# Attention prologue and rope split: per-half semaphores for the GpSimd adds and copies, and a new place for the second square-root pass on ScalarE

A Trainium2 kernel in raw Bass, reviewed for correctness before it was run.

## The reference

~~~python
import numpy as np
import jax
import jax.numpy as jnp
def _softmax(x, axis=-1):
    return jax.nn.softmax(x, axis=axis)
def _gelu(x):
    return jax.nn.gelu(x, approximate=True)
def _silu(x):
    return jax.nn.silu(x)
def _sigmoid(x):
    return jax.nn.sigmoid(x)
def _layernorm(x, axis=-1, eps=1e-05):
    m = jnp.mean(x, axis=axis, keepdims=True)
    v = jnp.var(x, axis=axis, keepdims=True)
    return (x - m) / jnp.sqrt(v + eps)
def _scatter_add(tgt, idx, src, axis=0):
    return tgt.at[idx].add(src)
def _segment_sum(src, seg, n):
    return jax.ops.segment_sum(src, seg, n)
kernel_name = 'mk_xattn_ffn_d1_seqx_r8_006601'
def setup_inputs(seed: int=0):
    np.random.seed(seed)
    _w = jnp.asarray
    def _rec_inputs():
        import jax
        import jax.numpy as jnp
        _rk = jax.random.key(seed)
        x = 7.22e-05 + 1 * jax.random.normal(jax.random.fold_in(_rk, 1), (16, 128, 256), jnp.float32)
        _lenS = 128 - jax.random.randint(jax.random.fold_in(_rk, 7), (16,), 0, max(1, 128 // 4) + 1, jnp.int32)
        _lenS2 = 128 - jax.random.randint(jax.random.fold_in(_rk, 8), (16,), 0, max(1, 128 // 4) + 1, jnp.int32)
        _ctx_1024P = jax.random.normal(jax.random.fold_in(_rk, 11), (16, 16, 128), jnp.float32)
        _ctx_1024c = jax.random.dirichlet(jax.random.fold_in(_rk, 511), 0.3 * jnp.ones((16,), jnp.float32), (16, 128))
        _ctx_1024t = jnp.einsum('bsk,bkd->bsd', _ctx_1024c, _ctx_1024P)
        _ctx_1024t = _ctx_1024t * jax.lax.rsqrt(jnp.mean(jnp.square(_ctx_1024t)) + 1e-12) * 0.953939
        ctx_1024 = -1.39393e-06 + 0.999914 * (_ctx_1024t + 0.3 * jax.random.normal(jax.random.fold_in(_rk, 611), (16, 128, 128), jnp.float32))
        fside_BxSx2_0 = jax.random.uniform(jax.random.fold_in(_rk, 12), (16, 128, 2), jnp.float32, 0.0, 0.999707)
        return (x, ctx_1024, fside_BxSx2_0)
    x, ctx_1024, fside_BxSx2_0 = _rec_inputs()
    def _L0_xattn_setup():
        import jax, jax.numpy as jnp
        import numpy as np
        DIM = 256
        CTX_DIM = 128
        N_HEADS = 32
        HEAD_DIM = DIM // N_HEADS
        POS_DIM = 2
        B, N, CTXN = (2, 256, 256)
        ROPE_BASE = 10000.0
        def apply_axial_rope(x, pos):
            b, n, h, d = x.shape
            p = pos.shape[-1]
            dpa = d // p
            half = dpa // 2
            freqs = ROPE_BASE ** (-jnp.arange(half, dtype=x.dtype) / half)
            ang = pos[..., :, None] * freqs
            cos = jnp.cos(ang)[:, :, None, :, :]
            sin = jnp.sin(ang)[:, :, None, :, :]
            xr = x.reshape(b, n, h, p, half, 2)
            x1, x2 = (xr[..., 0], xr[..., 1])
            out = jnp.stack([x1 * cos - x2 * sin, x1 * sin + x2 * cos], axis=-1)
            return out.reshape(b, n, h, d)
        key = jax.random.key(seed)
        ks = jax.random.split(key, 8)
        x = jax.random.normal(ks[0], (B, N, DIM), jnp.float32)
        ctx = jax.random.normal(ks[1], (B, CTXN, CTX_DIM), jnp.float32)
        pos_map = jax.random.uniform(ks[2], (B, N, POS_DIM), jnp.float32)
        ctx_pos_map = jax.random.uniform(ks[3], (B, CTXN, POS_DIM), jnp.float32)
        Wq = jax.random.normal(ks[4], (DIM, DIM), jnp.float32) / np.sqrt(DIM)
        Wkv = jax.random.normal(ks[5], (CTX_DIM, 2 * DIM), jnp.float32) / np.sqrt(CTX_DIM)
        Wout = jax.random.normal(ks[6], (DIM, DIM), jnp.float32) / np.sqrt(DIM)
        bout = jnp.zeros((DIM,), jnp.float32)
        return {'x': x, 'ctx': ctx, 'pos_map': pos_map, 'ctx_pos_map': ctx_pos_map, 'Wq': Wq, 'Wkv': Wkv, 'Wout': Wout, 'bout': bout}
    _L0_xattn_all = _L0_xattn_setup()
    _L0_xattn_in = {k: v for k, v in _L0_xattn_all.items() if k in ('Wq', 'Wkv', 'Wout', 'bout')}
    del _L0_xattn_all
    def _L0_ffn_setup():
        import jax, jax.numpy as jnp
        import numpy as np
        B, S, H = (1, 128, 256)
        I = 176
        E = 32
        K = 6
        G = 8
        TG = 3
        NSH = 2
        SCALE = 16.0
        C = 48
        def _moe_forward(x3, gate_w, w_gate_up, w_down, ws_gate_up, ws_down):
            b, s, h = x3.shape
            x = x3.reshape(-1, h)
            T = x.shape[0]
            logits = x @ gate_w.T
            grouped = logits.reshape(T, G, E // G)
            group_scores = jnp.max(grouped, axis=-1)
            _, group_idx = jax.lax.top_k(group_scores, TG)
            group_keep = jnp.zeros((T, G), bool).at[jnp.arange(T)[:, None], group_idx].set(True)
            masked = jnp.where(group_keep[..., None], grouped, 0.0)
            scores = masked.reshape(T, E)
            probs = jax.nn.softmax(scores.astype(jnp.float32), axis=-1)
            topk_w, topk_idx = jax.lax.top_k(probs, K)
            topk_w = topk_w * SCALE
            flat_e = topk_idx.reshape(-1)
            tok_idx = jnp.repeat(jnp.arange(T), K)
            oh = jax.nn.one_hot(flat_e, E, dtype=jnp.int32)
            pos = jnp.take_along_axis(jnp.cumsum(oh, axis=0) - 1, flat_e[:, None], axis=1)[:, 0]
            valid = pos < C
            slot = jnp.where(valid, flat_e * C + pos, E * C)
            buf = jnp.zeros((E * C + 1, h), x.dtype).at[slot].set(x[tok_idx])
            xb = buf[:E * C].reshape(E, C, h)
            gu = jnp.einsum('ech,ehf->ecf', xb, w_gate_up)
            g, u = jnp.split(gu, 2, axis=-1)
            act = jax.nn.silu(g) * u
            yb = jnp.einsum('eci,eih->ech', act, w_down)
            yflat = jnp.concatenate([yb.reshape(E * C, h), jnp.zeros((1, h), yb.dtype)], axis=0)
            y_pairs = yflat[slot].reshape(T, K, h)
            out = jnp.einsum('tk,tkh->th', topk_w.astype(x.dtype), y_pairs)
            gu_s = x @ ws_gate_up
            gs, us = jnp.split(gu_s, 2, axis=-1)
            out = out + jax.nn.silu(gs) * us @ ws_down
            return out.reshape(b, s, h)
        key = jax.random.key(seed)
        ks = jax.random.split(key, 6)
        s = 0.02
        return {'hidden_states': jax.random.normal(ks[0], (B, S, H), jnp.float32), 'gate_w': jax.random.normal(ks[1], (E, H), jnp.float32) * s, 'w_gate_up': jax.random.normal(ks[2], (E, H, 2 * I), jnp.float32) * s, 'w_down': jax.random.normal(ks[3], (E, I, H), jnp.float32) * s, 'ws_gate_up': jax.random.normal(ks[4], (H, 2 * I * NSH), jnp.float32) * s, 'ws_down': jax.random.normal(ks[5], (I * NSH, H), jnp.float32) * s}
    _L0_ffn_all = _L0_ffn_setup()
    _L0_ffn_in = {k: v for k, v in _L0_ffn_all.items() if k in ('gate_w', 'w_gate_up', 'w_down', 'ws_gate_up', 'ws_down')}
    del _L0_ffn_all
    return {'x': x, 'ctx_1024': ctx_1024, 'fside_BxSx2_0': fside_BxSx2_0, 'L0_xattn_Wq': _L0_xattn_in['Wq'], 'L0_xattn_Wkv': _L0_xattn_in['Wkv'], 'L0_xattn_Wout': _L0_xattn_in['Wout'], 'L0_xattn_bout': _L0_xattn_in['bout'], 'L0_ffn_gate_w': _L0_ffn_in['gate_w'], 'L0_ffn_w_gate_up': _L0_ffn_in['w_gate_up'], 'L0_ffn_w_down': _L0_ffn_in['w_down'], 'L0_ffn_ws_gate_up': _L0_ffn_in['ws_gate_up'], 'L0_ffn_ws_down': _L0_ffn_in['ws_down']}
def reference(x, ctx_1024, fside_BxSx2_0, L0_xattn_Wq, L0_xattn_Wkv, L0_xattn_Wout, L0_xattn_bout, L0_ffn_gate_w, L0_ffn_w_gate_up, L0_ffn_w_down, L0_ffn_ws_gate_up, L0_ffn_ws_down):
    import jax
    import jax.numpy as jnp
    def _L0_xattn_ref(x, ctx, pos_map, ctx_pos_map, Wq, Wkv, Wout, bout):
        import jax, jax.numpy as jnp
        import numpy as np
        DIM = 256
        CTX_DIM = 128
        N_HEADS = 32
        HEAD_DIM = DIM // N_HEADS
        POS_DIM = 2
        B, N, CTXN = (2, 256, 256)
        ROPE_BASE = 10000.0
        def apply_axial_rope(x, pos):
            b, n, h, d = x.shape
            p = pos.shape[-1]
            dpa = d // p
            half = dpa // 2
            freqs = ROPE_BASE ** (-jnp.arange(half, dtype=x.dtype) / half)
            ang = pos[..., :, None] * freqs
            cos = jnp.cos(ang)[:, :, None, :, :]
            sin = jnp.sin(ang)[:, :, None, :, :]
            xr = x.reshape(b, n, h, p, half, 2)
            x1, x2 = (xr[..., 0], xr[..., 1])
            out = jnp.stack([x1 * cos - x2 * sin, x1 * sin + x2 * cos], axis=-1)
            return out.reshape(b, n, h, d)
        b, n, _ = x.shape
        ctx_n = ctx.shape[1]
        q = (x @ Wq).reshape(b, n, N_HEADS, HEAD_DIM)
        k, v = jnp.split(ctx @ Wkv, 2, axis=-1)
        k = k.reshape(b, ctx_n, N_HEADS, HEAD_DIM)
        v = v.reshape(b, ctx_n, N_HEADS, HEAD_DIM)
        q = apply_axial_rope(q, pos_map)
        k = apply_axial_rope(k, ctx_pos_map)
        scale = 1.0 / np.sqrt(HEAD_DIM).astype(np.float32)
        logits = jnp.einsum('bqhd,bkhd->bhqk', q, k) * scale
        w = jax.nn.softmax(logits, axis=-1)
        attn = jnp.einsum('bhqk,bkhd->bqhd', w, v)
        attn = attn.reshape(b, n, N_HEADS * HEAD_DIM)
        return attn @ Wout + bout
    def _L0_ffn_ref(hidden_states, gate_w, w_gate_up, w_down, ws_gate_up, ws_down):
        import jax, jax.numpy as jnp
        import numpy as np
        B, S, H = (1, 128, 256)
        I = 176
        E = 32
        K = 6
        G = 8
        TG = 3
        NSH = 2
        SCALE = 16.0
        C = 48
        def _moe_forward(x3, gate_w, w_gate_up, w_down, ws_gate_up, ws_down):
            b, s, h = x3.shape
            x = x3.reshape(-1, h)
            T = x.shape[0]
            logits = x @ gate_w.T
            grouped = logits.reshape(T, G, E // G)
            group_scores = jnp.max(grouped, axis=-1)
            _, group_idx = jax.lax.top_k(group_scores, TG)
            group_keep = jnp.zeros((T, G), bool).at[jnp.arange(T)[:, None], group_idx].set(True)
            masked = jnp.where(group_keep[..., None], grouped, 0.0)
            scores = masked.reshape(T, E)
            probs = jax.nn.softmax(scores.astype(jnp.float32), axis=-1)
            topk_w, topk_idx = jax.lax.top_k(probs, K)
            topk_w = topk_w * SCALE
            flat_e = topk_idx.reshape(-1)
            tok_idx = jnp.repeat(jnp.arange(T), K)
            oh = jax.nn.one_hot(flat_e, E, dtype=jnp.int32)
            pos = jnp.take_along_axis(jnp.cumsum(oh, axis=0) - 1, flat_e[:, None], axis=1)[:, 0]
            valid = pos < C
            slot = jnp.where(valid, flat_e * C + pos, E * C)
            buf = jnp.zeros((E * C + 1, h), x.dtype).at[slot].set(x[tok_idx])
            xb = buf[:E * C].reshape(E, C, h)
            gu = jnp.einsum('ech,ehf->ecf', xb, w_gate_up)
            g, u = jnp.split(gu, 2, axis=-1)
            act = jax.nn.silu(g) * u
            yb = jnp.einsum('eci,eih->ech', act, w_down)
            yflat = jnp.concatenate([yb.reshape(E * C, h), jnp.zeros((1, h), yb.dtype)], axis=0)
            y_pairs = yflat[slot].reshape(T, K, h)
            out = jnp.einsum('tk,tkh->th', topk_w.astype(x.dtype), y_pairs)
            gu_s = x @ ws_gate_up
            gs, us = jnp.split(gu_s, 2, axis=-1)
            out = out + jax.nn.silu(gs) * us @ ws_down
            return out.reshape(b, s, h)
        return _moe_forward(hidden_states, gate_w, w_gate_up, w_down, ws_gate_up, ws_down)
    x = x + _L0_xattn_ref(_layernorm(x, axis=-1), ctx_1024, fside_BxSx2_0, fside_BxSx2_0, L0_xattn_Wq, L0_xattn_Wkv, L0_xattn_Wout, L0_xattn_bout)
    x = x + _L0_ffn_ref(_layernorm(x, axis=-1), L0_ffn_gate_w, L0_ffn_w_gate_up, L0_ffn_w_down, L0_ffn_ws_gate_up, L0_ffn_ws_down)
    return x
_drawn_inputs = setup_inputs
def setup_inputs(seed=0):
    import zlib
    import numpy as np
    out = dict(_drawn_inputs(seed))
    spreads = {'L0_xattn_bout': (0.0, 0.1)}
    factors = {'L0_ffn_gate_w': 3.912,
     'L0_ffn_w_gate_up': 2.972,
     'L0_ffn_w_down': 2.91,
     'L0_ffn_ws_gate_up': 3.235,
     'L0_ffn_ws_down': 3.263}
    for name, (base, spread) in spreads.items():
        noise = np.random.default_rng([zlib.crc32(name.encode()), seed]).standard_normal(out[name].shape)
        drawn = base * np.exp(spread * noise) if base else spread * noise
        out[name] = jnp.asarray(drawn.astype(out[name].dtype))
    for name, factor in factors.items():
        out[name] = (out[name] * factor).astype(out[name].dtype)
    return out
~~~

## The kernel before

This version passed the check below.

Parts that the change does not touch are left out, as marked.

~~~python
from contextlib import ExitStack
import numpy as np
import concourse.bass as bass
from concourse import mybir
ALU = mybir.AluOpType
ACT = mybir.ActivationFunctionType
AX = mybir.AxisListType
F32 = mybir.dt.float32
F16 = mybir.dt.float16
U32 = mybir.dt.uint32
P = 128
NB, D, DC = 16, 256, 128
NH, HD = 32, 8
QUADS, SLOT = NH // 4, 32
DK = D // P
MAXROW = 3 * HD
SCALE = float(1.0 / np.sqrt(np.float32(HD)))
EPS = 1e-5
TWO_PI = 6.283185
BIG = 12582912.0
NE, INNER, TOPK, CAP = 32, 176, 6, 48
GROUPS, TOPG = 8, 3
SHARED = 2 * INNER
ROUTE_SCALE = 16.0
RESIDENT, LOT = 20, 2
IH = INNER // 2
T = NB * P
NPAIR, LANE = NE // 2, 64
COUNT_ACT = 4
class Batch:
    def __init__(self, half, par):
        self.half, self.par = half + par // 2, par % 2
        self.n = 2 * self.half + self.par
    def __add__(self, k):
        return Batch(self.half, self.par + k) if k >= 0 or self.par + k >= 0 else Batch(self.half - 1, self.par + k + 2)
def at_least(eng, sem, count):
    if not isinstance(count, int) or count > 0:
        eng.wait_ge(sem, count)
def build(nc, x, ctx_in, pos, wq, wkv, wout, bout, gate_w, w_gu, w_dn, ws_gu, ws_dn, out):
    with ExitStack() as es:
        def keep(name, shape, dt=F32):
            return es.enter_context(nc.sbuf_tensor(name, shape, dt))
        def sem(name):
            return es.enter_context(nc.semaphore(name))
        X = keep("X", [P, NB, D])
        identf = keep("identf", [P, P])
        st2 = keep("st2", [P, NB, 6])
        ring = Ring(nc, keep, sem, w_gu, w_dn)
        ahead = Ahead(nc, keep, sem, gate_w, ws_gu, ws_dn)
        attention(nc, sem, X, identf, st2, ring, ahead, x, ctx_in, pos, wq, wkv, wout, bout)
        mixture(nc, sem, X, identf, st2, ring, ahead, out)
class Ring:
    def __init__(self, nc, keep, sem, w_gu, w_dn):
        self.gu = keep("ring_gu", [P, RESIDENT, DK, 2 * INNER])
        self.dn = keep("ring_dn", [IH, RESIDENT, 2, D])
        self.lot_in = [sem(f"lot_in{n}") for n in range(RESIDENT // LOT)]
        self.w_gu = w_gu.rearrange("e (c p) f -> p e c f", p=P)
        self.w_dn = w_dn.rearrange("e (p m) n -> p e m n", m=2)
    def load(self, eng, lot):
        e, place = lot * LOT, lot % len(self.lot_in)
        a = place * LOT
        for k in range(LOT):
            eng.dma_start(self.gu[:, a + k, :, :], self.w_gu[:, e + k]).then_inc(self.lot_in[place], 16)
        eng.dma_start(self.dn[:, a:a + LOT, :, :], self.w_dn[:, e:e + LOT]).then_inc(self.lot_in[place], 16)
    LOADS = 16 * (LOT + 1)
class Ahead:
    def __init__(self, nc, keep, sem, gate_w, ws_gu, ws_dn):
        self.gw = keep("gw", [NE, D])
        self.WSG = keep("WSG", [P, DK, 2 * SHARED])
        self.WSD = keep("WSD", [P, 3, D])
        self.zero = keep("zero", [P, D])
        self.gw_in, self.w2_in, self.zero_ok = sem("gw_in"), sem("w2_in"), sem("zero_ok")
        self.sources = gate_w, ws_gu, ws_dn
    def load(self, eng, part):
        gate_w, ws_gu, ws_dn = self.sources
        if part < DK:
            eng.dma_start(self.WSG[:, part, :], ws_gu[part * P:part * P + P]).then_inc(self.w2_in, 16)
        if part == DK:
            eng.dma_start(self.WSD[:, 0:2, :], ws_dn[0:2 * P].rearrange("(c p) n -> p c n", p=P)).then_inc(self.w2_in, 16)
        if part == DK + 1:
            eng.dma_start(self.WSD[0:SHARED - 2 * P, 2, :], ws_dn[2 * P:SHARED]).then_inc(self.w2_in, 16)
            eng.dma_start(self.gw[:, :], gate_w).then_inc(self.gw_in, 16)
    PARTS = DK + 2
def attention(nc, sem, X, identf, st2, ring, ahead, x, ctx_in, pos, wq, wkv, wout, bout):
    with ExitStack() as es:
        def sb(name, shape, dt=F32):
            return es.enter_context(nc.sbuf_tensor(name, shape, dt))
        POS = sb("POS", [P, NB, 2])
        WQ = sb("WQ", [P, DK, D])
        WKV = sb("WKV", [P, 2 * D])
        WO = sb("WO", [P, DK, D])
        BO = sb("BO", [P, D])
        identh = sb("identh", [P, P], F16)
        CT = [sb(f"CT{i}", [P, DC]) for i in range(2)]
        xn = sb("xn", [P, D])
        xcT = [sb(f"xcT{i}", [P, 3, P]) for i in range(2)]
        t1 = sb("t1", [P, 2 * D])
        t2 = sb("t2", [P, 2 * D])
        rot = sb("rot", [P, 2 * D])
        tokst = [sb(f"tokst{i}", [P, 2, NH, SLOT], F16) for i in range(2)]
        qst = [sb(f"qst{i}", [P, QUADS, P], F16) for i in range(2)]
        kT = sb("kT", [P, QUADS, P], F16)
        kz = [sb(f"kz{i}", [P, 4, QUADS, P], F16) for i in range(2)]
        V = [sb(f"V{i}", [P, NH, SLOT]) for i in range(2)]
        mx = [sb(f"mx{i}", [P, 4, 2], F16) for i in range(2)]
        mxs = [sb(f"mxs{i}", [8, P], F16) for i in range(2)]
        pw = [sb(f"pw{i}", [P, 4 * P]) for i in range(2)]
        OT = [sb(f"OT{i}", [P, 4, P]) for i in range(2)]
        rec = sb("rec", [P, 2, NH // 2])
        attn = sb("attn", [P, D])
        attnT = sb("attnT", [P, DK, P])
        st1 = sb("st1", [P, NB, 6])
        mv1 = sb("mv1", [P, NB, 2])
        rs1 = sb("rs1", [P, NB, 1])
        nb1 = sb("nb1", [P, NB, 1])
        ang = sb("ang", [P, 2, NB, 2, 2])
        turns = sb("turns", [P, 2, NB, 2, 2])
        RC = sb("RC", [P, NB, 4, 2])
        RS = sb("RS", [P, NB, 4, 2])
        bank = [es.enter_context(nc.psum_tensor(f"bank{i}", [P, 512], F32)) for i in range(8)]
        SB, STB, OB, M0, M1 = bank[0:2], bank[2:4], bank[4:6], bank[6], bank[7]
        x_in = [sem(f"x_in{i}") for i in range(4)]
        pos_in, w_in, bo_in = sem("pos_in"), sem("w_in"), sem("bo_in")
        ctx_in_s = [sem(f"ctx_in{i}") for i in range(2)]
        consts, consts2, kz_zero = sem("consts"), sem("consts2"), sem("kz_zero")
        stat1, mv1_ok, std1, rs1_ok = sem("stat1"), sem("mv1_ok"), sem("std1"), sem("rs1_ok")
        turn_s, sin_s, rope_tab = sem("turn_s"), sem("sin_s"), sem("rope_tab")
        xn_ok, x_biased = sem("xn_ok"), sem("x_biased")
        xcT_mm, xcT_ok = sem("xcT_mm"), sem("xcT_ok")
        qk_mm, rope_ok, rot_ok, hi_ok, tokst_ok = sem("qk_mm"), sem("rope_ok"), sem("rot_ok"), sem("hi_ok"), sem("tokst_ok")
        qstT_mm, kstT_mm, qst_ok, kT_ok = sem("qstT_mm"), sem("kstT_mm"), sem("qst_ok"), sem("kT_ok")
        kz_in = [sem(f"kz_in{i}") for i in range(2)]
        v_mm, v_ok = sem("v_mm"), sem("v_ok")
        s_mm, max_ok, mxT_mm, mxs_ok = sem("s_mm"), sem("max_ok"), sem("mxT_mm"), sem("mxs_ok")
        mr_in = [sem(f"mr_in{i}") for i in range(2)]
        st_mm, exp_ok, pv_mm, OT_ok = sem("st_mm"), sem("exp_ok"), sem("pv_mm"), sem("OT_ok")
        ob_mm, rec_ok, attn_ok = sem("ob_mm"), sem("rec_ok"), sem("attn_ok")
        attnT_mm, attnT_ok, wo_mm, x1_ok, st2_ok = (sem(n) for n in ("attnT_mm", "attnT_ok", "wo_mm", "x1_ok", "st2_ok"))
        xr = x.rearrange("b p d -> p b d")
        def periods(eng, period):
            for n in range(-3, 2):
                period(Batch(n // 2, n % 2))
            with eng.Fori(0, 5) as i:
                for u in range(2):
                    period(Batch(i, 2 + u))
            for n in range(12, NB + 1):
                period(Batch(n // 2, n % 2))
        def inside(b, lo=0, hi=NB - 1):
            return not isinstance(b.n, int) or lo <= b.n <= hi
        block = es.enter_context(nc.Block())
        @block.sync
        def _(sp):
            sp.dma_start(POS[:, :, :], pos.rearrange("b p a -> p b a")).then_inc(pos_in, 16)
            for c in range(4):
                sp.dma_start(X[:, 4 * c:4 * c + 4, :], xr[:, 4 * c:4 * c + 4, :]).then_inc(x_in[c], 16)
                if c == 0:
                    sp.dma_start(CT[0][:, :], ctx_in[0]).then_inc(ctx_in_s[0], 16)
                    sp.dma_start(WQ[:, :, :], wq.rearrange("(c p) n -> p c n", p=P)).then_inc(w_in, 16)
                    sp.dma_start(WKV[:, :], wkv).then_inc(w_in, 16)
                    sp.dma_start(WO[:, :, :], wout.rearrange("(c p) n -> p c n", p=P)).then_inc(w_in, 16)
                    sp.dma_start(BO[:, :], bout.rearrange("(a n) -> a n", a=1).broadcast_to([P, D])).then_inc(bo_in, 16)
            sp.wait_ge(kz_zero, 2)
            def period(b):
                m1, m4 = b + 1, b + 4
                if inside(m1):
                    if isinstance(b.n, int) and b.n < 1:
                        sp.wait_ge(kT_ok, m1.n + 1)
                    else:
                        sp.wait_ge(exp_ok, QUADS * b.n)
                    for j in range(4):
                        sp.dma_start(kz[m1.par][32 * j:32 * j + 32, j, :, :],
                                     kT[32 * j:32 * j + 32, :, :]).then_inc(kz_in[m1.par], 16)
                for g in (1, 3, 5, 7):
                    who, half = (b, (g + 3) // 2) if g < 5 else (m1, (g - 5) // 2)
                    if inside(who):
                        k = 4 * who.n + half
                        sp.wait_ge(mxs_ok, k + 1)
                        sp.dma_start(qst[who.par][MAXROW:P:SLOT, 2 * half:2 * half + 2, :],
                                     mxs[half % 2][:, :]).then_inc(mr_in[half % 2], 16)
                    if g == 1 and inside(m4):
                        at_least(sp, xcT_mm, m4.n - 1)
                        sp.wait_ge(consts, 2)
                        sp.dma_start(CT[m4.par][:, :], ctx_in[m4.n]).then_inc(ctx_in_s[m4.par], 16)
            periods(sp, period)
        @block.gpsimd
        def _(pool):
            pool.memset(identf[:, :], 0.0).then_inc(consts, 1)
            pool.memset(identh[:, :], 0.0).then_inc(consts, 1)
            pool.wait_ge(consts, 2)
            for m in (identf, identh):
                pool.affine_select(out=m[:, :], in_=m[:, :], compare_op=ALU.not_equal, fill=1.0, base=0,
                                   pattern=[[-1, P]], channel_multiplier=1).then_inc(consts2, 1)
            for i in range(2):
                pool.memset(tokst[i][:, :, :, MAXROW:SLOT], 0.0).then_inc(consts2, 1)
            pool.wait_ge(consts2, 4)
            for i in range(2):
                pool.memset(tokst[i][:, 1, :, MAXROW:MAXROW + 1], 1.0).then_inc(consts2, 1)
            for i in range(2):
                pool.memset(V[i][:, :, HD + 1:SLOT], 0.0).then_inc(consts, 1)
                pool.memset(V[i][:, :, HD:HD + 1], 1.0).then_inc(consts, 1)
            pool.memset(ahead.zero[:, :], 0.0).then_inc(ahead.zero_ok, 1)
            def split(m):
                at_least(pool, rope_ok, m.n + 1)
                at_least(pool, tokst_ok, 2 * m.n)
                for k, w in enumerate((1, 0)):
                    part = slice(w * D, w * D + D)
                    pool.tensor_tensor(rot[:, part], t1[:, part], t2[:, part], ALU.add).then_inc(rot_ok, 1)
                for k, w in enumerate((1, 0)):
                    pool.wait_ge(consts2, 6)
                    at_least(pool, rot_ok, 2 * m.n + 1 + k)
                    hi = tokst[m.par][:, w, :, 0:HD]
                    r = rot[:, w * D:w * D + D].rearrange("p (h d) -> p h d", d=HD)
                    pool.tensor_copy(hi, r).then_inc(hi_ok, 1)
                    pool.wait_ge(consts2, 6)
                    at_least(pool, hi_ok, 2 * m.n + 1 + k)
                    a = (2 - w) * HD
                    pool.tensor_tensor(tokst[m.par][:, w, :, a:a + HD], r, hi, ALU.subtract)
                    a = (1 + w) * HD
                    pool.tensor_copy(tokst[m.par][:, w, :, a:a + HD], hi).then_inc(tokst_ok, 1)
            def add_bias(m):
                at_least(pool, xn_ok, m.n + 1)
                pool.tensor_tensor(X[:, m.n, :], X[:, m.n, :], BO[:, :], ALU.add).then_inc(x_biased, 1)
            pool.wait_ge(bo_in, 16)
            def period(b):
                if inside(b + 3):
                    add_bias(b + 3)
                    split(b + 3)
            periods(pool, period)
        @block.scalar
        def _(act):
            act.wait_ge(turn_s, 5)
            act.activation(ang[:, :, :, :, :], turns[:, :, :, :, :], ACT.Sin, scale=TWO_PI).then_inc(sin_s, 1)
            def std(a, e, k):
                act.wait_ge(mv1_ok, 2 * k + 2)
                act.activation(rs1[:, a:e, 0], nb1[:, a:e, 0], ACT.Sqrt).then_inc(std1, 1)
            std(0, 4, 0)
            def norm(m):
                act.wait_ge(rs1_ok, 2 if isinstance(m.n, int) and m.n < 4 else 4)
                at_least(act, xcT_mm, m.n)
                act.activation(xn[:, :], X[:, m.n, :], ACT.Identity, bias=nb1[:, m.n, :],
                               scale=rs1[:, m.n, :]).then_inc(xn_ok, 1)
            def evac_xcT(m):
                at_least(act, xcT_mm, m.n + 1)
                at_least(act, v_mm, m.n - 1)
                act.copy(xcT[m.par][:, :, :], M1[:, 0:3 * P].rearrange("p (c t) -> p c t", c=3)).then_inc(xcT_ok, 1)
            norm(Batch(0, 0))
            std(4, NB, 1)
            def period(b):
                m1, m2, m3, m4, o = b + 1, b + 2, b + 3, b + 4, b + -1
                for g in range(QUADS):
                    if inside(b):
                        act.wait_ge(st_mm, QUADS * b.n + g + 1)
                        at_least(act, pv_mm, QUADS * b.n + g - 1)
                        act.activation(pw[g % 2][:, :], STB[g % 2][:, :], ACT.Exp, scale=SCALE).then_inc(exp_ok, 1)
                    if g == 0 and inside(m1):
                        at_least(act, v_mm, m1.n + 1)
                        at_least(act, pv_mm, QUADS * b.n)
                        act.copy(V[m1.par][:, :, 0:HD], M0[:, 0:D].rearrange("p (h d) -> p h d", d=HD)).then_inc(v_ok, 1)
                    if g == 0 and inside(m3):
                        evac_xcT(m3)
                    if g == 1 and inside(m1):
                            at_least(act, qstT_mm, m1.n + 1)
                            at_least(act, st_mm, QUADS * b.n)
                            act.copy(qst[m1.par][:, :, :], M0[:, :].bitcast(F16).rearrange("p (q t) -> p q t", q=QUADS)).then_inc(qst_ok, 1)
                    if g == 2 and inside(o):
                        evac_OT(o, 1)
                    if g == 3 and inside(m4):
                        norm(m4)
                    if g in (3, 6) and isinstance(b.n, int) and b.n < 2:
                        ring.load(act, 2 * (b.n + 3) + g // 6)
                    if g in (3, 6) and isinstance(b.n, int) and 12 <= b.n < 12 + ahead.PARTS // 2:
                        ahead.load(act, 2 * (b.n - 12) + g // 6)
                    if g == 5 and inside(b):
                        evac_OT(b, 0)
                    if g == 5 and inside(o):
                        act.wait_ge(attnT_mm, o.n + 1)
                        at_least(act, wo_mm, o.n)
                        act.copy(attnT[:, :, :], M0[:, D:2 * D].rearrange("p (c t) -> p c t", c=DK)).then_inc(attnT_ok, 1)
                    if g == 6 and inside(m2):
                        at_least(act, kstT_mm, m2.n + 1)
                        if inside(m1):
                            act.wait_ge(kz_in[m1.par], 64 * (m1.half + 1))
                        act.copy(kT[:, :, :], M1[:, :].bitcast(F16).rearrange("p (q t) -> p q t", q=QUADS)).then_inc(kT_ok, 1)
            def evac_OT(m, half):
                act.wait_ge(pv_mm, QUADS * m.n + 4 * half + 4)
                at_least(act, ob_mm, 2 * m.n + half - 1)
                act.copy(OT[half][:, :, :], OB[half][:, :].rearrange("p (q t) -> p q t", q=4)).then_inc(OT_ok, 1)
            periods(act, period)
        @block.vector
        def _(dve):
            freq = [float(np.float32(10000.0) ** np.float32(-f / 2)) for f in range(2)]
            dve.wait_ge(pos_in, 16)
            for f in range(2):
                for c in range(2):
                    dve.tensor_scalar(turns[:, c, :, :, f], POS[:, :, :], freq[f] / (2 * np.pi), 0.25 * c,
                                      ALU.mult, ALU.add).then_inc(turn_s, 1)
            dve.wait_ge(turn_s, 4)
            dve.tensor_scalar(ang[:, :, :, :, :], turns[:, :, :, :, :], BIG, BIG, ALU.add, ALU.subtract).then_inc(rope_tab, 1)
            dve.wait_ge(rope_tab, 1)
            dve.tensor_tensor(turns[:, :, :, :, :], turns[:, :, :, :, :], ang[:, :, :, :, :], ALU.subtract).then_inc(turn_s, 1)
            def statistics(a, e, k):
                for j in range(a, e):
                    if j % 4 == 0:
                        dve.wait_ge(x_in[j // 4], 16)
                    dve.bn_stats(st1[:, j, :], X[:, j, :]).then_inc(stat1, 1)
                for j in range(a, e):
                    dve.wait_ge(stat1, j + 1)
                    ins = dve.bn_aggr(mv1[:, j, :], st1[:, j, :])
                ins.then_inc(mv1_ok, 1)
                dve.wait_ge(mv1_ok, 2 * k + 1)
                dve.tensor_scalar(nb1[:, a:e, 0], mv1[:, a:e, 1], EPS, None, ALU.add).then_inc(mv1_ok, 1)
                if k == 0:
                    dve.wait_ge(sin_s, 1)
                    sin = ang[:, 0].rearrange("p b a f -> p b (a f)")
                    cos = ang[:, 1].rearrange("p b a f -> p b (a f)")
                    for r in range(2):
                        dve.tensor_copy(RC[:, :, :, r], cos)
                        dve.tensor_scalar(RS[:, :, :, r], sin, -1.0 if r == 0 else 1.0, None, ALU.mult).then_inc(rope_tab, 1)
                dve.wait_ge(std1, k + 1)
                dve.reciprocal(rs1[:, a:e, 0], rs1[:, a:e, 0]).then_inc(rs1_ok, 1)
                dve.wait_ge(rs1_ok, 2 * k + 1)
                dve.scalar_tensor_tensor(out=nb1[:, a:e, 0], in0=mv1[:, a:e, 0], scalar=-1.0, in1=rs1[:, a:e, 0],
                                         op0=ALU.mult, op1=ALU.mult).then_inc(rs1_ok, 1)
            statistics(0, 4, 0)
            for i in range(2):
                dve.memset(kz[i][:, :, :, :], 0.0).then_inc(kz_zero, 1)
            statistics(4, NB, 1)
            dve.wait_ge(rope_tab, 3)
            def rope_cos(m):
                at_least(dve, qk_mm, m.n + 1)
                at_least(dve, rot_ok, 2 * m.n)
                o1 = t1[:, :].rearrange("p (x a) -> p x a", a=8)
                rc = RC[:, m.n].rearrange("p a r -> p (a r)").unsqueeze(1).broadcast_to([P, 2 * NH, 8])
                dve.tensor_tensor(o1, M1[:, :].rearrange("p (x a) -> p x a", a=8), rc, ALU.mult)
            def rope_sin(m):
                qk = M1[:, :].rearrange("p (x a r) -> p x a r", a=4, r=2)
                o2 = t2[:, :].rearrange("p (x a r) -> p x a r", a=4, r=2)
                for r in range(2):
                    rs = RS[:, m.n, :, r].unsqueeze(1).broadcast_to([P, 2 * NH, 4])
                    ins = dve.tensor_tensor(o2[:, :, :, r], qk[:, :, :, 1 - r], rs, ALU.mult)
                ins.then_inc(rope_ok, 1)
            def row_max(m, u):
                dve.wait_ge(s_mm, QUADS * m.n + u + 1)
                if not (isinstance(m.n, int) and 4 * m.n + u // 2 < 2):
                    dve.wait_ge(mxT_mm, 4 * m.n + u // 2 - 1)
                dve.tensor_reduce(mx[u // 2 % 2][:, :, u % 2], SB[u % 2][:, :].rearrange("p (j t) -> p j t", j=4),
                                  axis=AX.X, op=ALU.max, negate=True).then_inc(max_ok, 1)
            def evac_max(m, half):
                k = 4 * m.n + half
                dve.wait_ge(mxT_mm, k + 1)
                at_least(dve, mr_in[half % 2], 16 * (2 * m.n + half // 2))
                dve.tensor_copy(mxs[half % 2][:, :], SB[1][0:8, 0:P // 2].bitcast(F16)).then_inc(mxs_ok, 1)
            def normalise(m, half):
                at_least(dve, ob_mm, 2 * m.n + half + 1)
                ob = OB[half][:, :].rearrange("p (h s) -> p h s", s=SLOT)
                at_least(dve, attn_ok, 2 * m.n + half)
                dve.reciprocal(rec[:, half, :], ob[:, :, HD]).then_inc(rec_ok, 1)
                at_least(dve, attnT_mm, m.n)
                dve.wait_ge(rec_ok, 2 * m.n + half + 1)
                dve.tensor_tensor(attn[:, half * P:half * P + P].rearrange("p (h d) -> p h d", d=HD), ob[:, :, 0:HD],
                                  rec[:, half, :].unsqueeze(2).broadcast_to([P, NH // 2, HD]), ALU.mult).then_inc(attn_ok, 1)
            def period(b):
                m1, m3, o = b + 1, b + 3, b + -1
                for g in range(QUADS):
                    if g == 7 and inside(o):
                        dve.wait_ge(wo_mm, o.n + 1)
                        dve.wait_ge(x_biased, o.n + 1)
                        dve.tensor_tensor(X[:, o.n, :], M0[:, 0:D], X[:, o.n, :], ALU.add).then_inc(x1_ok, 1)
                    if g % 2 == 1:
                        who, half = (b, (g + 3) // 2) if g < 5 else (m1, (g - 5) // 2)
                        if inside(who):
                            evac_max(who, half)
                    who, u = (b, g + 5) if g < 3 else (m1, g - 3)
                    if inside(who):
                        row_max(who, u)
                    if g == 7 and inside(o):
                        dve.wait_ge(x1_ok, o.n + 1)
                        dve.wait_ge(rope_tab, 3)
                        dve.bn_stats(st2[:, o.n, :], X[:, o.n, :]).then_inc(st2_ok, 1)
                    if g == 0 and inside(o):
                        normalise(o, 0)
                    if g == 3 and inside(m3):
                        rope_cos(m3)
                    if g == 3 and inside(o):
                        normalise(o, 1)
                    if g == 4 and inside(m3):
                        rope_sin(m3)
            periods(dve, period)
        @block.tensor
        def _(pe):
            pe.wait_ge(consts2, 2)
            def transpose_xc(m):
                at_least(pe, xn_ok, m.n + 1)
                pe.wait_ge(ctx_in_s[m.par], 16 * (m.half + 1))
                at_least(pe, rope_ok, m.n)
                at_least(pe, kT_ok, m.n - 1)
                for c in range(DK):
                    pe.transpose(M1[:, c * P:c * P + P], xn[:, c * P:c * P + P], identf[:, :])
                pe.transpose(M1[:, DK * P:DK * P + P], CT[m.par][:, :], identf[:, :]).then_inc(xcT_mm, 1)
            def project_k(m):
                at_least(pe, xcT_ok, m.n + 1)
                pe.matmul(M1[:, D:2 * D], xcT[m.par][:, DK, :], WKV[:, 0:D], start=True, stop=True)
            def project_q(m):
                for c in range(DK):
                    ins = pe.matmul(M1[:, 0:D], xcT[m.par][:, c, :], WQ[:, c, :], start=(c == 0), stop=(c == DK - 1))
                ins.then_inc(qk_mm, 1)
            def transpose_q(m):
                at_least(pe, tokst_ok, 2 * m.n + 2)
                at_least(pe, v_ok, m.n + 1)
                for q in range(QUADS):
                    ins = pe.transpose(M0[:, q * 64:q * 64 + 64].bitcast(F16), tokst[m.par][:, 0, 4 * q:4 * q + 4, :], identh[:, :])
                ins.then_inc(qstT_mm, 1)
            def transpose_k(m):
                at_least(pe, tokst_ok, 2 * m.n + 1)
                at_least(pe, rope_ok, min(m.n + 2, NB) if isinstance(m.n, int) else m.n + 2)
                for q in range(QUADS):
                    ins = pe.transpose(M1[:, q * 64:q * 64 + 64].bitcast(F16), tokst[m.par][:, 1, 4 * q:4 * q + 4, :], identh[:, :])
                ins.then_inc(kstT_mm, 1)
            def project_v(m):
                at_least(pe, x1_ok, m.n - 2)
                pe.matmul(M0[:, 0:D], xcT[m.par][:, DK, :], WKV[:, D:2 * D], start=True, stop=True).then_inc(v_mm, 1)
            def logits_q(m, u):
                if u == 0:
                    at_least(pe, qst_ok, m.n + 1)
                    pe.wait_ge(kz_in[m.par], 64 * (m.half + 1))
                at_least(pe, max_ok, QUADS * m.n + u - 1)
                if u % 2:
                    at_least(pe, mxs_ok, 4 * m.n + u // 2)
                pe.matmul(SB[u % 2][:, :], qst[m.par][:, u, :], kz[m.par][:, :, u, :], start=True, stop=True).then_inc(s_mm, 1)
            def transpose_max(m, half):
                pe.wait_ge(max_ok, QUADS * m.n + 2 * half + 2)
                pe.transpose(SB[1][0:8, 0:P // 2].bitcast(F16), mx[half % 2][:, :, :], identh[:, :]).then_inc(mxT_mm, 1)
            def logits_k(m, g):
                at_least(pe, exp_ok, QUADS * m.n + g - 1)
                if g % 2 == 0:
                    half = g // 2
                    pe.wait_ge(mr_in[half % 2], 16 * (2 * m.n + half // 2 + 1))
                for j in range(4):
                    ins = pe.matmul(STB[g % 2][:, j * P:j * P + P], kz[m.par][:, j, g, :], qst[m.par][:, g, :],
                                    start=True, stop=True)
                ins.then_inc(st_mm, 1)
            def weigh_values(m, g):
                pe.wait_ge(exp_ok, QUADS * m.n + g + 1)
                if isinstance(m.n, int) and m.n == 0 and g == 0:
                    pe.wait_ge(consts, 6)
                if g == 0:
# ... lines 447 to 458 left out
            def transpose_attn(m):
                pe.wait_ge(attn_ok, 2 * m.n + 2)
                pe.wait_ge(qst_ok, min(m.n + 3, NB) if isinstance(m.n, int) else m.n + 3)
                for c in range(DK):
                    ins = pe.transpose(M0[:, D + c * P:D + c * P + P], attn[:, c * P:c * P + P], identf[:, :])
# ... lines 464 to 507 left out
def mixture(nc, sem, X, identf, st2, ring, ahead, out):
    G4, R = 4, CAP // 4
    FC = [(0, 128), (128, 128), (256, SHARED - 256)]
    COUNTED = [r for n in range(R - COUNT_ACT) for r in (n, n + R - COUNT_ACT) if n < COUNT_ACT or r == n]
    HB = 6
    H_STORED = [16 * len(range(i, NB // 2, HB // 2)) for i in range(HB // 2)]
    ROW = D + NE
    with ExitStack() as es:
        def sb(name, shape, dt=F32):
            return es.enter_context(nc.sbuf_tensor(name, shape, dt))
        table = nc.dram_tensor("table", (T, ROW), F32, kind="Internal").ap()
        gw, WSG, WSD, zero, gw_in, w2_in = ahead.gw, ahead.WSG, ahead.WSD, ahead.zero, ahead.gw_in, ahead.w2_in
        odd = nc.dram_tensor("odd", (T + CAP, D), F32, kind="Internal").ap()
# ... lines 521 to 567 left out
        bank = [es.enter_context(nc.psum_tensor(f"mbank{i}", [P, 512], F32)) for i in range(8)]
        GU, TB, LG = bank[0:4], bank[5:7], bank[7]
        DN = bank[4], bank[7]
        EB, YB, ET = bank[0:3], bank[3:5], bank[5:7]
# ... lines 572 to 607 left out
        def _(pool):
# ... lines 609 to 627 left out
            def residual(k):
                for m in range(4 * k, 4 * k + 4):
                    pool.wait_ge(dn_ok, m + 1)
                    pool.tensor_tensor(X[:, m, :], X[:, m, :], ro[m % 2][:, :], ALU.add).then_inc(ro_ok, 1)
            def gather(i):
                for n in range(3 * i, 3 * i + 3):
# ... lines 634 to 662 left out
            for k in range(NPAIR):
                for w, to in ((0, out), (1, odd)):
# ... lines 665 to 667 left out
                    pool.indirect_dma_start(to[:, :], bass.IndirectOffsetOnAxis(ap=dst[:, 2 * k + w:2 * k + w + 1], axis=0),
                                            ys[k % 3][rows, :], None, compute_op=ALU.add).then_inc(add_in[w], 16)
            for w in range(2):
                pool.wait_ge(add_in[w], 16 * NPAIR)
            pool.dma_start(out[0:T, :], odd[0:T, :], accum_op=ALU.add, max_dma_last_dim=8192).then_inc(sum_in, 16)
            pool.wait_ge(sum_in, 16)
        @block.scalar
# ... lines 675 to 750 left out
        def _(dve):
# ... lines 752 to 759 left out
            dve.wait_ge(mv2_ok, 1)
            dve.tensor_scalar(nb2[:, :], mv2[:, :, 1], EPS, None, ALU.add).then_inc(mv2_ok, 1)
            dve.wait_ge(std2, 1)
            dve.reciprocal(rs2[:, :], rs2[:, :]).then_inc(rs2_ok, 1)
# ... lines 764 to 783 left out
            step(ins)
            step(dve.tensor_tensor(kp[0][:, :, :], kp[0][:, :, :], kp[1][:, :, :], ALU.add))
            step(dve.tensor_tensor(kp[0][:, :, :], kp[0][:, :, :], kp[2][:, :, :], ALU.add))
            step(dve.tensor_tensor(sc[:, :, :].rearrange("p b (g k) -> p b g k", g=GROUPS), lg,
                                   kp[0][:, :, :].unsqueeze(3).broadcast_to([P, NB, GROUPS, NE // GROUPS]), ALU.mult))
            step(dve.tensor_reduce(smx[:, :], sc[:, :, :], axis=AX.X, op=ALU.max))
            dve.tensor_tensor(sc[:, :, :], sc[:, :, :], smx[:, :].unsqueeze(2).broadcast_to([P, NB, NE]), ALU.subtract).then_inc(sc_ok, 1)
            dve.wait_ge(ex_ok, 1)
            step(dve.tensor_reduce(ssum[:, :], ex[:, :, :], axis=AX.X, op=ALU.add))
            step(dve.reciprocal(smx[:, :], ssum[:, :]))
            dve.scalar_tensor_tensor(out=wt[:, :, :], in0=ex[:, :, :], scalar=ROUTE_SCALE,
# ... lines 795 to 802 left out
            for k in range(TOPK):
# ... lines 804 to 806 left out
                if k:
                    step(dve.tensor_tensor(chosen[:, :, :], chosen[:, :, :], to[:, :, :], ALU.add))
            for g in range(G4):
                ins = dve.tensor_copy(chosen4[:, :, g, :], chosen[:, :, :])
            ins.then_inc(chosen_ok, 1)
            step(dve.tensor_scalar(own[:, :], own[:, :], 0.0, None, ALU.is_equal))
            step(dve.tensor_tensor(place[:, :, :], io64[:, :].unsqueeze(1).broadcast_to([P, R, 2 * LANE]),
                                   thr[:, :].unsqueeze(2).broadcast_to([P, R, 2 * LANE]), ALU.is_equal))
            dve.tensor_scalar(thr_half[:, :], thr[:, :], 0.5, None, ALU.add).then_inc(cnt_ok, 1)
            for c in range(4):
                dve.wait_ge(cum_mm, c + 1)
                dve.tensor_copy(cum[:, 512 * c:512 * c + 512], TB[c % 2][:, :]).then_inc(cum_ok, 1)
            dve.wait_ge(cum_ok, 4)
            for n, r in enumerate(COUNTED):
                if r < R - COUNT_ACT:
                    step(dve.tensor_scalar(junk, cum[:, :], thr[:, r:r + 1], None, ALU.is_le, ALU.add,
                                           accum_out=tok[:, r:r + 1]))
                else:
                    dve.wait_ge(cnt_act, r - (R - COUNT_ACT) + 1)
                    step(dve.tensor_scalar(tok[:, r:r + 1], tok[:, r:r + 1], 0.5, T / 2, ALU.mult, ALU.add))
                dve.tensor_scalar(toki[:, r:r + 1], tok[:, r:r + 1], float(T - 1), None, ALU.min).then_inc(toki_ok, 1)
            own_r = own[:, :].unsqueeze(1).broadcast_to([P, R, NE])
# ... lines 829 to 834 left out
            step(dve.tensor_scalar(inv[:, :], twp[0:CAP, 0, :], float(T), pcol[:, :], ALU.is_ge, ALU.mult))
            dve.tensor_tensor(dst[:, :], inv[:, :], twp[0:CAP, 0, :], ALU.add)
            for w in range(2):
                rows = slice(LANE * w, LANE * w + LANE)
# ... lines 839 to 970 left out
_INS = ["x", "ctx_1024", "fside_BxSx2_0", "L0_xattn_Wq", "L0_xattn_Wkv", "L0_xattn_Wout", "L0_xattn_bout",
        "L0_ffn_gate_w", "L0_ffn_w_gate_up", "L0_ffn_w_down", "L0_ffn_ws_gate_up", "L0_ffn_ws_down"]
def kernel(**inputs):
# ... lines 974 to 977 left out
    for name in _INS:
        a = np.ascontiguousarray(inputs[name])
        arrays[f"in_{name}"] = a
        args.append(nc.dram_tensor(f"in_{name}", a.shape, F32, kind="ExternalInput").ap())
    out = nc.dram_tensor("out", (T + CAP, D), F32, kind="ExternalOutput").ap()
# ... lines 983 to 986 left out
~~~

## The change

The change gives the query and key halves of the rope split their own `rot_ok` and `hi_ok` semaphores, so each half counts one increment per batch and its waits name exactly the instruction they depend on. It also moves `std(4, NB, 1)`, the square root for the layernorm statistics of batches 4 to 15, out of the ScalarE prologue and into the pipeline's warm-up period -2. ScalarE can then start on the first batches without waiting for all of X to load, and the root still comes before `norm(4)`.

~~~diff
--- before.py
+++ after.py
@@ -126,9 +126,10 @@
         stat1, mv1_ok, std1, rs1_ok = sem("stat1"), sem("mv1_ok"), sem("std1"), sem("rs1_ok")
         turn_s, sin_s, rope_tab = sem("turn_s"), sem("sin_s"), sem("rope_tab")
         xn_ok, x_biased = sem("xn_ok"), sem("x_biased")
         xcT_mm, xcT_ok = sem("xcT_mm"), sem("xcT_ok")
-        qk_mm, rope_ok, rot_ok, hi_ok, tokst_ok = sem("qk_mm"), sem("rope_ok"), sem("rot_ok"), sem("hi_ok"), sem("tokst_ok")
+        qk_mm, rope_ok, tokst_ok = sem("qk_mm"), sem("rope_ok"), sem("tokst_ok")
+        rot_ok, hi_ok = ([sem(f"{n}_{w}") for w in "qk"] for n in ("rot_ok", "hi_ok"))
         qstT_mm, kstT_mm, qst_ok, kT_ok = sem("qstT_mm"), sem("kstT_mm"), sem("qst_ok"), sem("kT_ok")
         kz_in = [sem(f"kz_in{i}") for i in range(2)]
         v_mm, v_ok = sem("v_mm"), sem("v_ok")
         s_mm, max_ok, mxT_mm, mxs_ok = sem("s_mm"), sem("max_ok"), sem("mxT_mm"), sem("mxs_ok")
@@ -201,19 +202,19 @@
             pool.memset(ahead.zero[:, :], 0.0).then_inc(ahead.zero_ok, 1)
             def split(m):
                 at_least(pool, rope_ok, m.n + 1)
                 at_least(pool, tokst_ok, 2 * m.n)
-                for k, w in enumerate((1, 0)):
+                for w in (1, 0):
                     part = slice(w * D, w * D + D)
-                    pool.tensor_tensor(rot[:, part], t1[:, part], t2[:, part], ALU.add).then_inc(rot_ok, 1)
-                for k, w in enumerate((1, 0)):
+                    pool.tensor_tensor(rot[:, part], t1[:, part], t2[:, part], ALU.add).then_inc(rot_ok[w], 1)
+                for w in (1, 0):
                     pool.wait_ge(consts2, 6)
-                    at_least(pool, rot_ok, 2 * m.n + 1 + k)
+                    at_least(pool, rot_ok[w], m.n + 1)
                     hi = tokst[m.par][:, w, :, 0:HD]
                     r = rot[:, w * D:w * D + D].rearrange("p (h d) -> p h d", d=HD)
-                    pool.tensor_copy(hi, r).then_inc(hi_ok, 1)
+                    pool.tensor_copy(hi, r).then_inc(hi_ok[w], 1)
                     pool.wait_ge(consts2, 6)
-                    at_least(pool, hi_ok, 2 * m.n + 1 + k)
+                    at_least(pool, hi_ok[w], m.n + 1)
                     a = (2 - w) * HD
                     pool.tensor_tensor(tokst[m.par][:, w, :, a:a + HD], r, hi, ALU.subtract)
                     a = (1 + w) * HD
                     pool.tensor_copy(tokst[m.par][:, w, :, a:a + HD], hi).then_inc(tokst_ok, 1)
@@ -243,9 +244,8 @@
                 at_least(act, xcT_mm, m.n + 1)
                 at_least(act, v_mm, m.n - 1)
                 act.copy(xcT[m.par][:, :, :], M1[:, 0:3 * P].rearrange("p (c t) -> p c t", c=3)).then_inc(xcT_ok, 1)
             norm(Batch(0, 0))
-            std(4, NB, 1)
             def period(b):
                 m1, m2, m3, m4, o = b + 1, b + 2, b + 3, b + 4, b + -1
                 for g in range(QUADS):
                     if inside(b):
@@ -265,8 +265,10 @@
                     if g == 2 and inside(o):
                         evac_OT(o, 1)
                     if g == 3 and inside(m4):
                         norm(m4)
+                    if g == 4 and isinstance(b.n, int) and b.n == -2:
+                        std(4, NB, 1)
                     if g in (3, 6) and isinstance(b.n, int) and b.n < 2:
                         ring.load(act, 2 * (b.n + 3) + g // 6)
                     if g in (3, 6) and isinstance(b.n, int) and 12 <= b.n < 12 + ahead.PARTS // 2:
                         ahead.load(act, 2 * (b.n - 12) + g // 6)
@@ -327,9 +329,9 @@
             statistics(4, NB, 1)
             dve.wait_ge(rope_tab, 3)
             def rope_cos(m):
                 at_least(dve, qk_mm, m.n + 1)
-                at_least(dve, rot_ok, 2 * m.n)
+                at_least(dve, rot_ok[0], m.n)
                 o1 = t1[:, :].rearrange("p (x a) -> p x a", a=8)
                 rc = RC[:, m.n].rearrange("p a r -> p (a r)").unsqueeze(1).broadcast_to([P, 2 * NH, 8])
                 dve.tensor_tensor(o1, M1[:, :].rearrange("p (x a) -> p x a", a=8), rc, ALU.mult)
             def rope_sin(m):
~~~

## The check

The check is the build for the chip, then a run in the instruction-level simulator with its race detector on. The run must end, and the outputs must be finite and agree with the reference within bounds. The ways it can end:

A. it passes
B. a data race: two accesses to the same memory (SBUF, PSUM or DRAM) that nothing orders, a PSUM bank conflict among them
C. a semaphore race: a wait that different increments can meet, or an increment or clear that is not ordered with a wait and can change what the wait sees
D. deadlock or hang: instructions wait on each other for ever, whether the build finds the cycle, the simulator stops, or the run times out
E. NaN or inf turns up in an output or on the way
F. wrong values: finite, but they differ from the reference by more than the check allows
G. a read of memory that was never written or still holds another tile's data, or an access out of bounds
H. the build refuses the kernel: no space, an operand or instruction that the hardware rules do not allow, or a check of the builder such as low-precision accumulation
I. the chip stops the program with an error

## The review, before the run

**Order of ScalarE against VectorE in the warm-up (least trusted).** `std(4, NB, 1)` was issued before `periods(act, period)`. It now runs at `g == 4` of the period with `b.n == -2`. VectorE has not moved: `statistics(4, NB, 1)` still comes before `periods(dve, period)`, and it contains `dve.wait_ge(std1, k + 1)`, so `std1 >= 2`. The only increments of `std1` are the two `std` calls, so VectorE enters no period until ScalarE has passed period -2, g 4.

ScalarE before that point:
- Prologue: `std(0, 4, 0)` and `norm(0)`. These need only `statistics(0, 4, 0)`, so they pass.
- Period -3: m3 = 0 and m4 = 1. `evac_xcT(0)` waits `xcT_mm >= 1`. `transpose_xc(0)` supplies it, because its `rope_ok` count is 0 and `at_least` skips the wait. `norm(1)` needs `rs1_ok >= 2` and `xcT_mm >= 1`, so it passes.
- Period -2, g 0: m3 = 1. `evac_xcT(1)` runs `at_least(act, xcT_mm, m.n + 1)`, so `xcT_mm >= 2`. This needs `transpose_xc(1)`.

`transpose_xc(1)` on TensorE has `at_least(pe, rope_ok, m.n)`, so `rope_ok >= 1`. That wait is needed: the transposes overwrite `M1[:, 0:384]`, which holds batch 0's projections until rope has read them. The only increment of `rope_ok` is at the end of `rope_sin`. `rope_sin(0)` belongs to VectorE's period -3 at g 4, after `statistics(4, NB, 1)` in program order.

The cycle is therefore:
- VectorE waits `std1 >= 2`, held by ScalarE at period -2, g 4.
- ScalarE waits `xcT_mm >= 2` at period -2, g 0, held by TensorE.
- TensorE waits `rope_ok >= 1`, held by VectorE's `rope_sin(0)`.

No count comes from elsewhere. `norm(2)` at g 3 of the same period also waits `xcT_mm >= 2`, so the call sits behind two blocked waits. GpSimd stops as well, in `split(0)` on `rope_ok >= 1`. Period -3 would have been early enough, since everything before g 4 there depends only on batch 0's transpose and the first statistics.

**Other users of the second statistics.** `norm(4)` runs in period 0 and waits `rs1_ok >= 4`. The placement respects that consumer but not the VectorE instructions queued behind the statistics.

**`mv1_ok`.** The increments are 1 and 2 for k = 0, and 3 and 4 for k = 1. `std(4, NB, 1)` waits for 4. Safe.

**`rot_ok` and `hi_ok`.** List order "qk" gives index 0 to q and index 1 to k, which matches `w`. Each gets one increment per batch, and the waits for `m.n + 1` match. No use of the old scalar name remains in the visible code. Two extra semaphores are a small addition.

**`rope_cos` against the adds.** It now waits only `rot_ok[0] >= m.n`, the q add, which GpSimd issues after the k add. It overwrites both halves of `t1`, so the k add's reads are covered only by in-order completion on GpSimd. Each Q7 core takes its instructions in order and a completion needs all eight, so this looks sound. A strict race detector could still object. The first time it matters is `rope_cos(1)`, which this run never reaches.

**`tokst` writes.** `tokst_ok >= 2 * m.n` and the copy-to-subtract order through `hi_ok[w]` are unchanged in strength.

**Shared tables.** `rs1[:, 4:NB]` and `nb1[:, 4:NB]` are disjoint from the columns that `norm(0)` to `norm(3)` read, so the move opens no overlap there.

**SP.** `kz_zero` is raised between the two statistics calls, so SP starts and loads `CT[1]`. It does not take part in the cycle.

**Numerics, shapes, build rules.** No operand, layout or arithmetic changes.

Chances: A 3%, B 2%, C 1%, D 92%, E 0.5%, F 0.5%, G 0.5%, H 0.3%, I 0.2%.

Forecast: D

## The result

The version deadlocked.

~~~text
DeadlockException: Deadlock detected!
simulate(): machine quiescent with 28 timeline(s) still parked — deadlock:
  core 0 I-1076: parked on SemWait { wait: SyncWait { sync_type: semaphore, id: 127, ant_name: Some("std1"), wait_mode: sem_ge_imm, wait_value: Some(2), wait_reg: None }, receive_overhead_ns: 7 }
  core 0 I-1078: parked on DeviceAcquire { device: Engine { engine: DVE, component: WAIT_STAGE }, role: OTHER, parts: DeviceParts { mask: 65535, mode: 0 } }
  core 0 I-1080: parked on DeviceAcquire { device: Engine { engine: DVE, component: WAIT_STAGE }, role: OTHER, parts: DeviceParts { mask: 65535, mode: 0 } }
  core 0 I-1737: parked on DeviceAcquire { device: Engine { engine: PE, component: WAIT_STAGE }, role: OTHER, parts: DeviceParts { mask: 65535, mode: 0 } }
  core 0 I-1737: parked on SemWait { wait: SyncWait { sync_type: semaphore, id: 137, ant_name: Some("rope_ok"), wait_mode: sem_ge_imm, wait_value: Some(1), wait_reg: None }, receive_overhead_ns: 29 }
  core 0 I-1738: parked on DeviceAcquire { device: Engine { engine: PE, component: WAIT_STAGE }, role: OTHER, parts: DeviceParts { mask: 65535, mode: 0 } }
  core 0 I-1739: parked on DeviceAcquire { device: Engine { engine: PE, component: WAIT_STAGE }, role: OTHER, parts: DeviceParts { mask: 65535, mode: 0 } }
  core 0 I-1741: parked on DeviceAcquire { device: Engine { engine: PE, component: WAIT_STAGE }, role: OTHER, parts: DeviceParts { mask: 65535, mode: 0 } }
  core 0 I-1742: parked on DeviceAcquire { device: Engine { engine: PE, component: WAIT_STAGE }, role: OTHER, parts: DeviceParts { mask: 65535, mode: 0 } }
  core 0 I-1743: parked on DeviceAcquire { device: Engine { engine: PE, component: WAIT_STAGE }, role: OTHER, parts: DeviceParts { mask: 65535, mode: 0 } }
  core 0 I-1745: parked on DeviceAcquire { device: Engine { engine: PE, component: WAIT_STAGE }, role: OTHER, parts: DeviceParts { mask: 65535, mode: 0 } }
  core 0 I-271: parked on SemWait { wait: SyncWait { sync_type: semaphore, id: 137, ant_name: Some("rope_ok"), wait_mode: sem_ge_imm, wait_value: Some(1), wait_reg: None }, receive_overhead_ns: 35 }
  core 0 I-272: parked on DeviceAcquire { device: Engine { engine: Pool, component: WAIT_STAGE }, role: OTHER, parts: DeviceParts { mask: 65535, mode: 0 } }
  core 0 I-274: parked on DeviceAcquire { device: Engine { engine: Pool, component: WAIT_STAGE }, role: OTHER, parts: DeviceParts { mask: 65535, mode: 0 } }
[cut]
~~~

## The repair

A later version passed the same check. Against the failing version:

~~~diff
--- before.py
+++ after.py
@@ -260,19 +260,19 @@
                         evac_xcT(m3)
                     if g == 1 and inside(m1):
                             at_least(act, qstT_mm, m1.n + 1)
                             at_least(act, st_mm, QUADS * b.n)
                             act.copy(qst[m1.par][:, :, :], M0[:, :].bitcast(F16).rearrange("p (q t) -> p q t", q=QUADS)).then_inc(qst_ok, 1)
                     if g == 2 and inside(o):
                         evac_OT(o, 1)
                     if g == 3 and inside(m4):
                         norm(m4)
-                    if g == 4 and isinstance(b.n, int) and b.n == -2:
+                    if g == 1 and isinstance(b.n, int) and b.n == -3:
                         std(4, NB, 1)
                     if g in (3, 6) and isinstance(b.n, int) and b.n < 2:
                         ring.load(act, 2 * (b.n + 3) + g // 6)
                     if g in (3, 6) and isinstance(b.n, int) and 12 <= b.n < 12 + ahead.PARTS // 2:
                         ahead.load(act, 2 * (b.n - 12) + g // 6)
                     if g == 5 and inside(b):
                         evac_OT(b, 0)
                     if g == 5 and inside(o):
                         act.wait_ge(attnT_mm, o.n + 1)
~~~

## Why

**The fault.** The change deletes `std(4, NB, 1)` from ScalarE's prologue and reissues it under `if g == 4 and isinstance(b.n, int) and b.n == -2:`. VectorE's program is not moved with it. There `statistics(4, NB, 1)` still stands before `periods(dve, period)`, and inside it stands `dve.wait_ge(std1, k + 1)` with k = 1. `std1` is incremented only in `std`, once per call, so the second `std` call is the only source of the value 2.

**Code order on each engine.**

- VectorE: `statistics(0, 4, 0)`, the two `kz` memsets, `statistics(4, NB, 1)` with its wait for `std1 >= 2`, and then `periods`. Its first `rope_sin` is `rope_sin(0)`, at g 4 of period -3, after that wait.
- ScalarE: `std(0, 4, 0)`, `norm(0)`, and period -3 with `evac_xcT(0)` at g 0 and `norm(1)` at g 3. Period -2 then has `evac_xcT(1)` at g 0, `norm(2)` at g 3, and only then `std(4, NB, 1)` at g 4.
- TensorE: `transpose_xc(0)` comes first and has no `rope_ok` wait, because its count is 0. `transpose_xc(1)` has `at_least(pe, rope_ok, m.n)`, a wait for 1, before the transposes that raise `xcT_mm` to 2.

**Events.** Batch 0 is normalised, transposed and evacuated, so `xcT_mm` is 1. VectorE raises `mv1_ok` to 4, which is all the second `std` needs, and parks on `std1 >= 2`. The holder is ScalarE's second `std`.

ScalarE cannot reach that call. `evac_xcT(1)` runs `at_least(act, xcT_mm, m.n + 1)`, a wait for 2, and the holder is `transpose_xc(1)` on TensorE. TensorE parks there on `rope_ok >= 1`, whose holder is `rope_sin(0)` on VectorE, behind the wait where VectorE is already parked. The cycle is closed.

**The message.** It prints a wait on `std1` with `wait_value: Some(2)`. It also prints two waits on `rope_ok` with `wait_value: Some(1)`. One is I-1737, which is also parked on the PE wait stage. The other, I-271, prints no engine, but the next entries are on the Pool wait stage. That fits `split(0)`, which begins with `at_least(pool, rope_ok, m.n + 1)`. GpSimd is stalled by the cycle and is not part of it.

**The repair.** Its one changed line is `if g == 1 and isinstance(b.n, int) and b.n == -3:`. The only ScalarE period work now ahead of the root is `evac_xcT(0)`. It waits for `xcT_mm >= 1`, which `transpose_xc(0)` supplies without VectorE's rope. At g 1 of period -3 no other branch is live, since b is -3 and m1 is -2. The root then needs only `mv1_ok >= 4`, which VectorE raises before it waits on `std1`. So `std1` reaches 2, VectorE enters its periods, and `rope_sin(0)` releases TensorE.

This cures the fault. No wait was removed or weakened, and the dependency graph has lost its cycle.

The splitting of `rot_ok` and `hi_ok` has nothing to do with the deadlock. The repair leaves it in place and the later version passes, race detector included.

**Not settled.** The printed part of the message is cut and does not show ScalarE's own parked wait. That it is `xcT_mm >= 2` follows from the code. TensorE's order of calls per period lies in left-out lines. By the printed code, any g of period -3 would also break the cycle (not run).

## On a chip

It would hang on a chip as well, because three engines wait on semaphores that only the others' blocked instructions raise. This rests on the code and on the Trainium skill's "Debugging Trainium Hangs" page, which lists an unsatisfiable set of semaphore waits as a cause of kernel hangs; no chip run is shown.

## The review in hindsight

The review forecast D and was right. The deciding step was to follow the moved call to the waiter that had not moved: "VectorE enters no period until ScalarE has passed period -2, g 4." It then listed ScalarE's waits ahead of the new position and found `evac_xcT(1)` needing `xcT_mm >= 2`. From there it went through `at_least(pe, rope_ok, m.n)` back to `rope_sin(0)`.

The message agrees on the two links it prints, `std1 >= 2` and `rope_ok >= 1`. GpSimd's stall in `split(0)` was also foreseen. The remark that period -3 would have been early enough agrees with the repair, which uses g 1 of that period.

Its remaining doubt was `rope_cos` waiting only on `rot_ok[0]`. It said the wait looks sound but thought a strict race detector might object. The repaired version keeps that wait and passes with the detector on, so the small chance left for B was fair and the reading of in-order completion held in the simulator. No real flaw shows.

## What to carry to other kernels

When an instruction is moved later in one engine's program, find every wait on the semaphore it raises, and check what each waiting engine has queued behind that wait. Then list every wait the moving engine now meets before the new place, and trace each to its source. Here the new place still came before `norm(4)`, the first ScalarE user of the second statistics, but the direct consumer of the root is VectorE's reciprocal, and VectorE's whole pipeline stood behind its wait on `std1`. In a software pipeline the warm-up trips need this trace with real batch numbers, because a move of one period can decide, as here, whether the wait ahead concerns batch 0, whose slot guard is skipped, or batch 1, whose guard is not.
